# A change to a kernel

A Trainium2 kernel in raw Bass. Each change is traced through the code before it is run; then its result is given, and at the end why.

## The inputs

From the reference program:

~~~python
kernel_name = 'mk_hybrid_d1_jaxref_r4_6a0e86'
~~~

The reference program's inputs, by name, type and shape:

~~~text
L0_attn_a_x: float32 [4, 1024, 256]
L0_attn_a_w_qkv: float32 [768, 256]
L0_attn_a_w_gated: float32 [256, 256]
L0_attn_a_w_proj: float32 [256, 256]
L0_attn_a_gn_weight: float32 [256]
L0_attn_a_gn_bias: float32 [256]
L0_attn_b_time_maa_x: float32 [256]
L0_attn_b_time_maa_wkvrg: float32 [5, 256]
L0_attn_b_tm_w1: float32 [256, 160]
L0_attn_b_tm_w2: float32 [5, 32, 256]
L0_attn_b_time_decay: float32 [256]
L0_attn_b_td_w1: float32 [256, 64]
L0_attn_b_td_w2: float32 [64, 256]
L0_attn_b_time_faaaa: float32 [16, 16]
L0_attn_b_Wr: float32 [256, 256]
L0_attn_b_Wk: float32 [256, 256]
L0_attn_b_Wv: float32 [256, 256]
L0_attn_b_Wg: float32 [256, 256]
L0_attn_b_Wo: float32 [256, 256]
L0_attn_b_ln_w: float32 [256]
L0_attn_b_ln_b: float32 [256]
L0_ffn_Wg: float32 [8, 256]
L0_ffn_bg: float32 [8]
L0_ffn_w1: float32 [8, 512, 256]
L0_ffn_w2: float32 [8, 256, 256]
~~~

## The kernel

This version passes the check below. Parts that the changes do not touch are left out, as marked.

~~~python
from contextlib import ExitStack
import concourse.bass as bass
from concourse import mybir
ALU = mybir.AluOpType
ACT = mybir.ActivationFunctionType
F32 = mybir.dt.float32
BF16 = mybir.dt.bfloat16
AX = mybir.AxisListType.X
P = 128
C = 256
KT = C // P
B, T = 4, 1024
TILES = B * T // P
TPB = T // P
NH, HD = 16, 16
HPT = P // HD
EPS = 1e-5
BANK = 512
def moments(dve, stats, scratch, mean, vare, step, first, n):
    even, odd = stats[:, :, 0:3], stats[:, :, 3:6]
    total, apart, squares = scratch[:, 0, :], scratch[:, 1, :], scratch[:, 2, :]
    dve.tensor_tensor(total, even[:, :, 1], odd[:, :, 1], ALU.add).then_inc(step, 1)
    dve.tensor_tensor(apart, even[:, :, 1], odd[:, :, 1], ALU.subtract).then_inc(step, 1)
    dve.tensor_tensor(squares, even[:, :, 2], odd[:, :, 2], ALU.add).then_inc(step, 1)
    dve.wait_ge(step, first + 1)
    dve.tensor_scalar(mean, total, 0.5, None, ALU.mult).then_inc(step, 1)
    dve.wait_ge(step, first + 2)
    dve.tensor_tensor(apart, apart, apart, ALU.mult).then_inc(step, 1)
    dve.wait_ge(step, first + 3)
    dve.tensor_scalar(squares, squares, 1.0 / n, EPS, ALU.mult, ALU.add).then_inc(step, 1)
    dve.wait_ge(step, first + 6)
    dve.scalar_tensor_tensor(vare, apart, 0.25, squares, ALU.mult, ALU.add).then_inc(step, 1)
MOMENT_STEPS = 7
def retention(nc, d, x, x_loaded, x_stats):
    with ExitStack() as ctx:
        def sb(name, shape, dt=F32):
            return ctx.enter_context(nc.sbuf_tensor("ret_" + name, shape, dt))
        def ps(name, shape):
            return ctx.enter_context(nc.psum_tensor("ret_" + name, shape, F32))
        def sem(name):
            return ctx.enter_context(nc.semaphore("ret_" + name))
        w_qk = sb("w_qk", [P, KT, 2 * C])
        w_v = sb("w_v", [P, KT, C])
        w_gate = sb("w_gate", [P, KT, C])
# ... lines 45 to 47 left out
        ident = sb("ident", [P, P])
# ... lines 49 to 54 left out
        expo = sb("expo", [P, TPB])
        stats = sb("stats", [P, TPB, 6])
        scratch = sb("scratch", [P, 3, TPB])
        mean = sb("mean", [P, TPB])
        vare = sb("vare", [P, TPB])
        rstd = sb("rstd", [P, TPB])
        xn = sb("xn", [P, 2, C])
        xnt = sb("xnt", [P, 2, KT, P])
# ... lines 63 to 89 left out
        ps_xt, ps_v = ps_xv[:, 0:C], ps_xv[:, C:2 * C]
# ... lines 91 to 97 left out
        zeroed = sem("zeroed")
        ln_stats = sem("ln_stats")
        ln_moments = sem("ln_moments")
        ln_rstd = sem("ln_rstd")
        xn_ready = sem("xn_ready")
        xt_in_psum = sem("xt_in_psum")
        xnt_ready = sem("xnt_ready")
# ... lines 105 to 126 left out
        x_added = sem("x_added")
# ... lines 128 to 131 left out
        consts = [(causal[:], d["causal"]), (rope_cos[:, 1:, :], d["rope_cos"][:, 1:, :]),
                  (rope_sin[:, 1:, :], d["rope_sin"][:, 1:, :]), (same_head[:], d["same_head"]),
                  (head_mean[:], d["head_mean"]), (gn_w[:], d["a_gn_w"]), (gn_b[:], d["a_gn_b"]),
                  (w_proj[:], d["a_w_proj"])]
# ... lines 136 to 142 left out
            def _(sp):
                for s in starts_at_one:
                    sp.sem_inc(s, 1)
        with nc.Block() as block:
            @block.sync
            def _(sp):
                for b in range(B):
                    sp.wait_ge(x_loaded, b * 16)
                    sp.dma_start(x[:, b * TPB:(b + 1) * TPB, :], d["x"][:, b * TPB:(b + 1) * TPB, :]) \
                        .then_inc(x_loaded, 16)
                    if b == 0:
                        for tile, array in first_consts:
                            sp.dma_start(tile, array).then_inc(first_consts_loaded, 16)
                        for tile, array in consts:
                            sp.dma_start(tile, array).then_inc(consts_loaded, 16)
                sp.wait_ge(x_loaded, 16 * B)
                sp.wait_ge(first_consts_loaded, 16 * len(first_consts))
                sp.wait_ge(consts_loaded, 16 * len(consts))
            @block.gpsimd
            def _(pool):
                pool.memset(expo[:], -0.5).then_inc(zeroed, 1)
                pool.memset(v_heads[:], 0.0).then_inc(zeroed, 1)
                pool.wait_ge(zeroed, 2)
                def ln_root(b):
                    pool.wait_ge(ln_moments, (b + 1) * MOMENT_STEPS)
                    pool.tensor_tensor(rstd[:], vare[:], expo[:], ALU.pow).then_inc(ln_rstd, 1)
                def sum_rotation(b, c):
                    pool.wait_ge(rope_parts, 1 + (b * TPB + c + 1) * 3)
                    if not (isinstance(b, int) and b == 0 and c < 2):
                        pool.wait_ge(y_in_psum, 1 + b * TPB + c - 1)
                    pool.tensor_tensor(roped[:, c % 2, :], rope_t1[:], rope_t2[:], ALU.add).then_inc(rope_done, 1)
                def sum_state(b, c):
                    pool.wait_ge(state_masked, 1 + b * (TPB - 1) + c + 1)
                    pool.tensor_tensor(state[:], state[:], state_add[:], ALU.add).then_inc(state_ready, 1)
                def gn_inverse_root(b):
                    pool.wait_ge(gn_step, b * GN_STEPS + 9)
                    pool.tensor_tensor(gn_rstd[:], gn_vare[:], expo[:, 0:KT], ALU.pow).then_inc(gn_root, 1)
                def run(b, first, last):
                    for t in range(TPB):
                        sum_rotation(b, t)
                        if t == 0 and not first:
                            sum_state(b - 1, TPB - 2)
                        if t >= 3:
                            sum_state(b, t - 2)
                        if t == 4 and not first:
                            gn_inverse_root(b - 1)
                        if t == TPB - 2 and not last:
                            ln_root(b + 1)
                ln_root(0)
                run(0, True, False)
                with pool.Fori(1, B - 1) as b:
                    run(b, False, False)
                run(B - 1, False, True)
                sum_state(B - 1, TPB - 2)
                gn_inverse_root(B - 1)
# ... lines 198 to 467 left out
                def stats_of_out(b, pair):
                    dve.wait_ge(x_added, b * PAIRS + pair + 1)
                    for n in range(2):
                        def tile(ap):
                            return ap[:, 2 * pair + n:, :][:, bass.ds(b * TPB, 1), :]
                        dve.bn_stats(tile(x_stats), tile(x)).then_inc(x_stats_ready, 1)
# ... lines 474 to 531 left out
NE = 8
DIGIT = (NE - 1).bit_length()
FF = 256
TOPK = 2
TOKENS = TILES * P
UNROLL = 4
NTILES = -(-(TOPK * TILES + NE - 1) // UNROLL) * UNROLL
LAG = 2
# ... lines 540 to 552 stand in the diff
        CHOICES = TOPK * TILES
# ... lines 554 to 560 stand in the diff
# ... lines 561 to 569 left out
        expo = sb("expo", [P, TILES])
        scratch = sb("scratch", [P, 3, TILES])
        mean = sb("mean", [P, TILES])
        vare = sb("vare", [P, TILES])
        rstd = sb("rstd", [P, TILES])
        logits = sb("logits", [P, TILES, NE])
# ... lines 576 to 602 left out
        from_row = sb("from_row", [P, NTILES], mybir.dt.uint32)
        to_row = sb("to_row", [P, NTILES], mybir.dt.uint32)
        passed = sb("passed", [P, NTILES, NE])
# ... lines 606 to 618 stand in the diff
# ... lines 619 to 623 left out
        ps_l = ps("ps_l", [P, BANK])
        ps_h = ps("ps_h", [P, 2, BANK])
# ... lines 626 to 634 stand in the diff
        ln_moments = sem("ln_moments")
        ln_rstd = sem("ln_rstd")
        xn_ready = sem("xn_ready")
# ... lines 638 to 643 stand in the diff
# ... lines 644 to 648 left out
# ... lines 649 to 655 stand in the diff
# ... lines 656 to 661 left out
# ... lines 662 to 672 stand in the diff
                    d["f_w2"][:, :, k, :]) for k in range(KT)]
        def one_pass(ap):
            return ap.bitcast(mybir.dt.float32r)
        consts = [(w_gate, "f_w_gate"), (b_gate, "f_b_gate"), (ident, "ident"), (tri_f, "tri"),
                  (rank_of, "rank_of"), (fills, "fills"), (count_f, "count"), (part_no, "part_no"), (spill, "spill")]
        act_t_in_bank = ps_a[:, 0:C].rearrange("p (k t) -> p k t", k=KT)
# ... lines 679 to 685 stand in the diff
        (TOP1, EQ1, RANK1, BEST1, FIRST, REST, TOP2, EQ2, RANK2, BEST2, SECOND, GAP, CHOSEN,
         RUN, EXCL, SLOT, OVER, TILES_OF, TILES_END, ROW, SHIFT, PLACED, HIT1, POS1, HIT2, POS2,
# ... lines 688 to 694 stand in the diff
                for s in semaphores:
                    pool.sem_clear(s)
        with nc.Block() as block:
            @block.sync
# ... lines 699 to 730 stand in the diff
                pool.memset(ones[:], 1.0).then_inc(constants_ready, 1)
                pool.memset(ones_row[:], 1.0).then_inc(constants_ready, 1)
                pool.memset(expert_f[:], 0.0).then_inc(constants_ready, 1)
                pool.wait_ge(ln_moments, MOMENT_STEPS)
                pool.wait_ge(constants_ready, 4)
# ... lines 736 to 745 stand in the diff
                    pool.wait_ge(partition_numbers, g + 1)
                    pool.tensor_tensor(number[:, group, 1, :], number[:, group, 1, :],
                                       count[:, group].unsqueeze(2).to_broadcast([P, GROUP, NTILES]), ALU.mult) \
# ... lines 749 to 755 stand in the diff
                            pool.wait_ge(xst_in_psum, n - UNROLL + 1)
                        pool.indirect_dma_start(xs[:, n % UNROLL, :], None, xn_rows[:],
                                                bass.IndirectOffsetOnAxis(ap=from_row[:, n:n + 1], axis=0)) \
                            .then_inc(xs_loaded[n % UNROLL], 16)
# ... lines 760 to 764 left out
                for n in range(STEPS):
                    i = n * UNROLL + UNROLL - 1
                    for s in range(TOPK):
                        pool.wait_ge(weighted, n * TOPK + s + 1)
                        if s > 0:
                            pool.wait_ge(pool_x_added, n * TOPK + s)
                        pool.tensor_tensor(x[:, i, :], x[:, i, :], back[:, n % 4, s, UNROLL - 1, :], ALU.add) \
                            .then_inc(pool_x_added, 1)
# ... lines 773 to 784 stand in the diff
                    group = slice(g * GROUP, (g + 1) * GROUP)
                    act.wait_ge(tiles_marked, g + 1)
                    act.activation(number[:, group, 0, :], number[:, group, 1, :], ACT.Copy, scale=part_no[:]) \
# ... lines 788 to 824 left out
                for n in range(STEPS):
                    act.wait_ge(back_loaded[n % 4], (n // 4 + 1) * 16 * TOPK)
                    i = n * UNROLL + UNROLL - 1
                    for s in range(TOPK):
                        returned = back[:, n % 4, s, UNROLL - 1, :]
                        act.activation(returned, returned, ACT.Copy, scale=weight[:, s, i:i + 1]).then_inc(weighted, 1)
# ... lines 831 to 858 stand in the diff
                    mm = pe.matmul(ps_a[:, n * TILES * NE:(n + 1) * TILES * NE], mask[:], chosen[:], start=True, stop=True)
                mm.then_inc(counts_in_psum, 1)
                for g in range(GROUPS):
                    pe.wait_ge(rows_marked, g + 1)
                    pe.wait_ge(choice_numbers, g + 1)
                    for i in range(g * GROUP, (g + 1) * GROUP):
                        mm = pe.matmul(ps_o[:, 0, 0:2 * NTILES], at_row[:, i, :], number[:, i, :, :],
# ... lines 866 to 902 left out
                def turn_of_loop(turn):
# ... lines 904 to 915 left out
                    if last:
                        transpose_act(NTILES - 1, UNROLL - 1)
# ... lines 918 to 924 stand in the diff
# ... lines 925 to 930 left out
            def _(dve):
# ... lines 932 to 938 left out
                dve.wait_ge(consts_loaded, 16 * len(consts))
                dve.tensor_copy(tri[:], tri_f[:]).then_inc(casts_ready, 1)
                dve.tensor_copy(count[:], count_f[:]).then_inc(casts_ready, 1)
                for n in range(STEPS):
# ... lines 943 to 961 stand in the diff
                done(dve.tensor_tensor(hits[:], logits[:], each(top[:, 0, :]), ALU.is_equal))
# ... lines 963 to 1019 left out
                done(dve.tensor_tensor(tile_row[:], place[:], in_tile[:], ALU.subtract))
# ... lines 1021 to 1026 stand in the diff
                        return ap.unsqueeze(dim).to_broadcast([P, GROUP, n])
                    dve.tensor_tensor(number[:, group, 1, :], over_group(count[:, 0:NTILES], NTILES, 1),
# ... lines 1029 to 1034 stand in the diff
                done(dve.tensor_tensor(choice[:], choice_at[:], ps_o[:, 0, 0:NTILES], ALU.add))
# ... lines 1036 to 1097 left out
                with dve.Fori(2, TURNS - 1) as turn:
                    turn_of_loop(turn)
                turn_of_loop(TURNS - 1)
# ... lines 1101 to 1106 stand in the diff
                        for j in range(UNROLL - 1):
                            i = n * UNROLL + j
                            if s > 0:
# ... lines 1110 to 1116 stand in the diff
TC = 512
CT = TC // P
# ... lines 1119 to 1123 left out
def recurrence(nc, d, x, x_stats, name="rec"):
    with ExitStack() as ctx:
        def sb(n, shape, dt=F32):
            return ctx.enter_context(nc.sbuf_tensor(f"{name}_{n}", shape, dt))
        def ps(n, shape):
            return ctx.enter_context(nc.psum_tensor(f"{name}_{n}", shape, F32))
        def sem(n):
            return ctx.enter_context(nc.semaphore(f"{name}_{n}"))
        ident = sb("ident", [P, P])
        v_centre = sb("v_centre", [P, P])
        v_mean = sb("v_mean", [P, P])
        k_to_v = sb("k_to_v", [P, P])
        collect = sb("collect", [P, 4, 32])
        spread_f = sb("spread_f", [P, 4, P])
        spread = sb("spread", [P, 4, P], BF16)
# ... lines 1139 to 1147 left out
        ln_w = sb("ln_w", [P, KT])
# ... lines 1149 to 1160 stand in the diff
        mixed = sb("mixed", [P, 2, KT, TC])
# ... lines 1162 to 1174 left out
        add = [sb(f"add{n}", [P, TC + 1]) for n in range(4)]
# ... lines 1176 to 1182 left out
        gated = sb("gated", [P, KT, TC])
# ... lines 1184 to 1193 stand in the diff
        xt_in_psum = sem("xt_in_psum")
        first_column = sem("first_column")
        xnt_ready = sem("xnt_ready")
# ... lines 1197 to 1224 left out
        gated_ready = sem("gated_ready")
# ... lines 1226 to 1237 stand in the diff
        PARTS = ["x0", "x1", "var_last", "hid0", "hid1", "out0", "w0", "w1", "out1", "v0", "v1", "d", "k0", "k1",
# ... lines 1239 to 1249 left out
            run(B - 1, 1, True, False, False)
# ... lines 1251 to 1256 stand in the diff
                for f in range(NMIX):
                    row = LORA * f % P
                    sp.dma_start(tm_w2[row:row + LORA, f, :], d["b_tm_w2"][LORA * f:LORA * (f + 1), :]) \
                        .then_inc(loaded, 16)
                sp.dma_start(td_w2[0:LORA_D, :], d["b_td_w2"]).then_inc(loaded, 16)
                sp.wait_ge(zeroed, 4)
                with sp.Fori(0, B) as b:
                    for h in range(CPB):
                        sp.wait_ge(v_split, (b * CPB + h + 1) * 5)
                        for part in range(3):
                            for g in range(4):
                                sp.dma_start(v_rows[h][32 * part:32 * part + 32, :, g, :],
                                             v_part[part][32 * g:32 * g + 32, :, :]).then_inc(v_rows_loaded, 16)
# ... lines 1270 to 1283 stand in the diff
                for h in range(CPB):
                    op = pool.memset(wt[h][:, :, 0:1], 1.0)
                op.then_inc(zeroed, 1)
                pool.wait_ge(zeroed, N_ZEROED)
# ... lines 1288 to 1292 left out
                def run(batch, h, scan, maps, first):
                    c = batch * CPB + h
                    for m in range(SCANS):
                        if scan:
# ... lines 1297 to 1300 left out
                                pool.wait_ge(y_in_psum, c * FOURS + (m - READS) // 4 + 1)
# ... lines 1302 to 1310 stand in the diff
                                mix(c + 1, V)
# ... lines 1312 to 1316 left out
                                mix(c + 1, G)
# ... lines 1318 to 1326 stand in the diff
                        act.wait_ge(y_centred, c * KT + k)
                    act.activation(y_raw[:], ps_y[:, k, :], ACT.Copy).then_inc(y_raw_ready, 1)
# ... lines 1329 to 1342 left out
                def run(batch, h, scan, maps, first):
# ... lines 1344 to 1346 left out
                    for m in range(SCANS):
# ... lines 1348 to 1359 left out
                        if not maps:
# ... lines 1361 to 1366 stand in the diff
                            for i in range(2):
                                act.wait_ge(xt_in_psum, nxt * 2 + i + 1)
# ... lines 1369 to 1374 stand in the diff
                        if m == 7:
# ... lines 1376 to 1407 left out
                        if scan and h == 0:
                            act.wait_ge(state_ready, c * SCANS + m + 1)
                            act.activation(carry[:, m:m + 1], state[m % 4][:, TC:TC + 1], ACT.Copy).then_inc(carried, 1)
                halves((run, act.Fori))
                raw(CHUNKS - 1, 1)
                squares(CHUNKS - 1, 1)
# ... lines 1414 to 1422 stand in the diff
# ... lines 1423 to 1462 left out
                def run(batch, h, scan, maps, first):
# ... lines 1464 to 1471 left out
                    for m in range(SCANS):
# ... lines 1473 to 1501 left out
                        if maps:
                            if m == 2:
                                for i in range(2):
# ... lines 1505 to 1510 left out
                                    for t in range(2):
                                        for k in range(KT):
# ... lines 1513 to 1518 stand in the diff
# ... lines 1519 to 1595 left out
                for i in range(2):
                    pe.wait_ge(x_added, (CHUNKS - 1) * 2)
# ... lines 1598 to 1605 stand in the diff
# ... lines 1606 to 1622 left out
                def stats_of_out(c, i):
                    dve.wait_ge(x_added, c * 2 + i + 1)
                    for t in range(2):
                        def tile(ap):
                            return ap[:, 2 * i + t:, :][:, bass.ds(c * CT, 1), :]
                        dve.bn_stats(tile(x_stats), tile(x)).then_inc(x_stats_ready, 1)
# ... lines 1629 to 1635 left out
                def run(batch, h, scan, maps, first):
# ... lines 1637 to 1639 left out
                    for m in range(SCANS):
# ... lines 1641 to 1667 left out
# ... lines 1668 to 1682 stand in the diff
                        if m == 5:
# ... lines 1684 to 1748 left out
    k_to_v = (head[:, None] == vrow_h[None, :]).astype(f)
    collect = np.stack([k_to_v[:, :32] * (vrow_v[:32] == value) for value in range(4)], axis=1).astype(f)
    spread = np.zeros((P, 4, P), f)
    for part in range(3):
# ... lines 1753 to 1765 left out
def _laid_out(i):
    import numpy as np
    i = {k: np.asarray(v) for k, v in i.items()}
    def rows(w):
        return w.reshape(-1, P, w.shape[1]).transpose(1, 0, 2)
# ... lines 1771 to 1780 left out
    out = {
        "x": i["L0_attn_a_x"].reshape(TILES, P, C).transpose(1, 0, 2),
# ... lines 1783 to 1789 stand in the diff
        "b_maa": b["time_maa_wkvrg"][maps].reshape(5, KT, P).transpose(2, 0, 1),
        "b_tm_w1": rows(b["tm_w1"].reshape(C, 5, -1)[:, maps].reshape(C, -1)),
# ... lines 1792 to 1815 left out
def program(nc, d, out):
    xn_rows = nc.dram_tensor("xn_rows", (TOKENS, C), F32, kind="Internal").ap()
    y_rows = nc.dram_tensor("y_rows", (Y_ROWS, C), F32, kind="Internal").ap()
# ... lines 1819 to 1835 stand in the diff
# ... lines 1836 to 1843 left out
~~~

## The check

Each version is built for the chip and then run in the instruction-level simulator with its race detector on. The run must end, and the outputs must be finite and agree with the reference within bounds. A version can fail by a data race, a semaphore race, a deadlock, NaN or inf, wrong values, a read of memory that it has not written, or a refusal by the build. The simulator fills memory that was never written with NaN and refuses most reads of bytes that still belong to an earlier tile.

## Change 1, to the kernel above

~~~diff
--- before.py
+++ after.py
@@ -540,13 +540,13 @@
 PACKS = LAG + UNROLL + 1
 SPILL = TOPK * TOKENS
 Y_ROWS = SPILL + NTILES * P
-def experts(nc, d, x, ln_stats, name, xn_rows, y_rows):
+def experts(nc, d, x, ln_stats, name, xn_rows, y_rows, xs_loaded, ys_stored, new_stats=None, out=None):
     with ExitStack() as ctx:
         def sb(n, shape, dt=F32):
             return ctx.enter_context(nc.sbuf_tensor(f"{name}_{n}", shape, dt))
         def ps(n, shape):
             return ctx.enter_context(nc.psum_tensor(f"{name}_{n}", shape, F32))
-        semaphores = []
+        semaphores = [*xs_loaded, *ys_stored]
         def sem(n):
             semaphores.append(ctx.enter_context(nc.semaphore(f"{name}_{n}")))
             return semaphores[-1]
@@ -554,7 +554,7 @@
         E_COLUMNS = 2 * FF
         w1 = [[sb(f"w1_{part}{k}", [P, NE * E_COLUMNS]) for k in range(KT)] for part in ("high", "low")]
         w2 = [sb(f"w2_{k}", [P, NE * E_COLUMNS]) for k in range(KT)]
-        w_gate = sb("w_gate", [P, KT, NE])
+        w_gate = sb("w_gate", [P, KT, 32])
         b_gate = sb("b_gate", [P, NE])
         ident = sb("ident", [P, P])
         tri_f = sb("tri_f", [P, P])
@@ -606,13 +606,15 @@
         expert_f = sb("expert_f", [P, LAG + NTILES + 1])
         experts_f = sb("experts_f", [P, NTILES // UNROLL])
         experts_of = sb("experts_of", [P, NTILES // UNROLL], mybir.dt.int32)
-        with ExitStack() as routing:
-            def routing_sb(n, shape, dt=F32):
-                return routing.enter_context(nc.sbuf_tensor(f"{name}_{n}", shape, dt))
-            xn = routing_sb("xn", [P, 4, UNROLL, C])
-            xnt = routing_sb("xnt", [P, 2, KT, UNROLL * P])
-            at_row = routing_sb("at_row", [P, CHOICES, P], BF16)
-            number = routing_sb("number", [P, CHOICES, 2, NTILES], BF16)
+        with ExitStack() as stage:
+            def stage_sb(n, shape, dt=F32):
+                return stage.enter_context(nc.sbuf_tensor(f"{name}_{n}", shape, dt))
+            xn = stage_sb("xn", [P, 4, UNROLL, C])
+            xnt = stage_sb("xnt", [P, 4, KT, UNROLL * P])
+            logits_t = stage_sb("logits_t", [P, UNROLL * P])
+        with ExitStack() as stage:
+            at_row = stage_sb("at_row", [P, CHOICES, P], BF16)
+            number = stage_sb("number", [P, CHOICES, 2, NTILES], BF16)
         xs = sb("xs", [P, UNROLL, C])
         xst = sb("xst", [P, 2, 2, KT, P])
         silu_g = sb("silu_g", [P, 2, FF])
@@ -626,9 +628,11 @@
         ps_a = ps("ps_a", [P, BANK])
         ps_o = ps("ps_o", [P, 2, BANK])
         ps_xt = [ps_t, ps_h]
-        weights_loaded = sem("weights_loaded")
-        weights_high = sem("weights_high")
-        weights_split = sem("weights_split")
+        weights_loaded = [sem(f"weights_loaded{n}") for n in range(2 * KT)]
+        first_high = sem("first_high")
+        second_high = sem("second_high")
+        first_split = sem("first_split")
+        second_split = sem("second_split")
         consts_loaded = sem("consts_loaded")
         constants_ready = sem("constants_ready")
         casts_ready = sem("casts_ready")
@@ -638,6 +642,8 @@
         xn_stored = [sem(f"xn_stored{h}") for h in range(4)]
         xt_in_psum = sem("xt_in_psum")
         xnt_ready = sem("xnt_ready")
+        logits_t_in_psum = sem("logits_t_in_psum")
+        logits_t_ready = sem("logits_t_ready")
         logits_in_psum = sem("logits_in_psum")
         logits_ready = sem("logits_ready")
         route_step = sem("route_step")
@@ -649,7 +655,6 @@
         choice_numbers = sem("choice_numbers")
         choices_in_psum = sem("choices_in_psum")
         packing = sem("packing")
-        xs_loaded = [sem(f"xs_loaded{u}") for u in range(UNROLL)]
         xst_in_psum = sem("xst_in_psum")
         xst_high = sem("xst_high")
         xst_ready = sem("xst_ready")
@@ -662,11 +667,12 @@
         y_in_psum = sem("y_in_psum")
         y_half_out = sem("y_half_out")
         ys_ready = sem("ys_ready")
-        ys_stored = [sem(f"ys_stored{u}") for u in range(UNROLL)]
         back_loaded = [sem(f"back_loaded{h}") for h in range(4)]
         x_added = sem("x_added")
         pool_x_added = sem("pool_x_added")
         weighted = sem("weighted")
+        out_stored = sem("out_stored")
+        new_stats_ready = sem("new_stats_ready")
         weights = [(*(w1[part][k][:].rearrange("p (e c) -> p e c", e=NE) for part in range(2)), d["f_w1"][:, :, k, :])
                    for k in range(KT)] + \
                   [(*(w2[k][:].rearrange("p (e s c) -> p e s c", e=NE, s=2)[:, :, part, :] for part in range(2)),
@@ -679,7 +685,7 @@
         def xt_in_bank(u):
             return ps_t[:, u % 2, 0:C].rearrange("p (k t) -> p k t", k=KT)
         STEPS = TILES // UNROLL
-        ROUTE_TURNS = STEPS // 4
+        ROUNDS = STEPS // 4
         TURNS = NTILES // UNROLL
         GROUPS = 4
         GROUP = CHOICES // GROUPS
@@ -688,7 +694,6 @@
          INTEGER, MASKED, IN_TILE, TILE_ROW, TILE_OF, HUNDREDS, CHOICE, SECOND_AT, SPILL_AT, CHOICE_AT, FROM_ROW, TO_ROW,
          SUM, SHARE, SHARE2, PASSED, EXPERT, CLAMP, EXPERTS_OF) = range(1, 46)
         starts_at_one = [xst_ready, act_ready, act_t_ready, ys_ready]
-        starts_at_two = [xt_in_psum, xnt_ready, logits_in_psum]
         with nc.Block() as block:
             @block.gpsimd
             def _(pool):
@@ -699,32 +704,45 @@
             def _(sp):
                 for s in starts_at_one:
                     sp.sem_inc(s, 1)
-                for s in starts_at_two:
-                    sp.sem_inc(s, 2)
         with nc.Block() as block:
             @block.sync
             def _(sp):
                 for tile, n in consts:
                     sp.dma_start(tile[:], d[n]).then_inc(consts_loaded, 16)
-                for _, low, array in weights:
-                    sp.dma_start(low[:], array).then_inc(weights_loaded, 16)
+                def load_weights(n):
+                    _, low, array = weights[n]
+                    sp.dma_start(low[:], array).then_inc(weights_loaded[n], 16)
                 for n in range(STEPS):
+                    if n % 4 == 0:
+                        load_weights(n // 4)
                     sp.wait_ge(xn_ready, n + 1)
                     sp.dma_start(xn_rows.rearrange("(i p) c -> p i c", p=P)[:, n * UNROLL:(n + 1) * UNROLL, :],
                                  xn[:, n % 4, :, :]).then_inc(xn_stored[n % 4], 16)
+                for n in range(KT, len(weights)):
+                    load_weights(n)
                 for u in range(UNROLL):
                     sp.wait_ge(ys_stored[u], 16 * TURNS)
+                def store_out(n):
+                    sp.wait_ge(x_added, TOPK * (UNROLL - 1) * (n + 1))
+                    sp.wait_ge(pool_x_added, TOPK * (n + 1))
+                    if out is not None:
+                        tiles = slice(n * UNROLL, (n + 1) * UNROLL)
+                        sp.dma_start(out[:, tiles, :], x[:, tiles, :]).then_inc(out_stored, 16)
                 for n in range(STEPS):
                     if n >= 4:
-                        sp.wait_ge(x_added, TOPK * (UNROLL - 1) * (n - 3))
-                        sp.wait_ge(pool_x_added, TOPK * (n - 3))
+                        store_out(n - 4)
                     for s in range(TOPK):
                         sp.dma_start(back[:, n % 4, s, :, :],
                                      y_rows[s * TOKENS:(s + 1) * TOKENS, :].rearrange("(i p) c -> p i c", p=P)
                                      [:, n * UNROLL:(n + 1) * UNROLL, :]).then_inc(back_loaded[n % 4], 16)
+                for n in range(STEPS - 4, STEPS):
+                    store_out(n)
+                if out is not None:
+                    sp.wait_ge(out_stored, 16 * STEPS)
                 for h in range(4):
                     sp.wait_ge(back_loaded[h], 16 * TOPK * STEPS // 4)
-                sp.wait_ge(weights_loaded, 16 * len(weights))
+                for loaded in weights_loaded:
+                    sp.wait_ge(loaded, 16)
             @block.gpsimd
             def _(pool):
                 pool.memset(expo[:], -0.5).then_inc(constants_ready, 1)
@@ -736,10 +754,10 @@
                 for g in range(GROUPS):
                     part = slice(g * TILES // GROUPS, (g + 1) * TILES // GROUPS)
                     pool.tensor_tensor(rstd[:, part], vare[:, part], expo[:, part], ALU.pow).then_inc(ln_rstd, 1)
-                for n, (high, low, _) in enumerate(weights):
-                    pool.wait_ge(weights_high, n + 1)
+                for n, (high, low, _) in enumerate(weights[:KT]):
+                    pool.wait_ge(first_high, n + 1)
                     for e in range(NE):
-                        pool.tensor_tensor(one_pass(low[:, e]), low[:, e], high[:, e], ALU.subtract).then_inc(weights_split, 1)
+                        pool.tensor_tensor(one_pass(low[:, e]), low[:, e], high[:, e], ALU.subtract).then_inc(first_split, 1)
                 for g in range(GROUPS):
                     group = slice(g * GROUP, (g + 1) * GROUP)
                     pool.wait_ge(casts_ready, 2)
@@ -749,7 +767,7 @@
                         .then_inc(choice_numbers, 1)
                 pool.wait_ge(route_step, TO_ROW)
                 for h in range(4):
-                    pool.wait_ge(xn_stored[h], 16 * ROUTE_TURNS)
+                    pool.wait_ge(xn_stored[h], 16 * ROUNDS)
                 for n in range(NTILES + 2 * UNROLL):
                     if n < NTILES:
                         if n >= UNROLL:
@@ -773,12 +791,19 @@
                 pool.wait_ge(pool_x_added, STEPS * TOPK)
             @block.scalar
             def _(act):
-                with act.Fori(0, ROUTE_TURNS) as turn:
-                    for h in range(4):
-                        n = turn * 4 + h
-                        act.wait_ge(xt_in_psum, 2 + n + 1)
-                        act.wait_ge(logits_in_psum, 2 + n - 1)
-                        act.activation(xnt[:, h % 2, :, :], ps_xt[h % 2][:], ACT.Copy).then_inc(xnt_ready, 1)
+                for n in range(STEPS):
+                    act.wait_ge(xt_in_psum, n + 1)
+                    if n >= 4:
+                        act.wait_ge(logits_t_in_psum, n // 4)
+                    act.activation(xnt[:, n % 4, :, :], ps_xt[n % 2][:], ACT.Copy).then_inc(xnt_ready, 1)
+                    if n % 4 == 3:
+                        act.wait_ge(logits_t_in_psum, n // 4 + 1)
+                        if n >= 4:
+                            act.wait_ge(logits_in_psum, n // 4)
+                        act.activation(logits_t[:], ps_l[:], ACT.Copy).then_inc(logits_t_ready, 1)
+                for n, (high, low, _) in enumerate(weights[KT:]):
+                    act.wait_ge(weights_loaded[KT + n], 16)
+                    act.activation(one_pass(high[:]), low[:], ACT.Copy).then_inc(second_high, 1)
                 act.wait_ge(route_step, GAP)
                 act.activation(odds[:], gap[:], ACT.Exp).then_inc(odds_ready, 1)
                 for g in range(GROUPS):
@@ -831,28 +856,37 @@
             @block.tensor
             def _(pe):
                 pe.wait_ge(consts_loaded, 16 * len(consts))
-                def transpose_norm(n, h):
+                def transpose_norm(n):
                     pe.wait_ge(xn_ready, n + 1)
-                    pe.wait_ge(xnt_ready, 2 + n - 1)
+                    if n >= 2:
+                        pe.wait_ge(xnt_ready, n - 1)
                     for j in range(UNROLL):
                         for k in range(KT):
-                            mm = pe.transpose(ps_xt[h % 2][:, k, j * P:(j + 1) * P],
-                                              xn[:, h, j, k * P:(k + 1) * P], ident[:])
+                            mm = pe.transpose(ps_xt[n % 2][:, k, j * P:(j + 1) * P],
+                                              xn[:, n % 4, j, k * P:(k + 1) * P], ident[:])
                     mm.then_inc(xt_in_psum, 1)
-                def gate_logits(turn, h):
-                    pe.wait_ge(xnt_ready, 2 + turn * 4 + h + 1)
+                def gate_logits(n):
+                    pe.wait_ge(xnt_ready, 4 * n + 4)
+                    if n >= 1:
+                        pe.wait_ge(logits_t_ready, n)
+                    for k in range(KT):
+                        for h in range(4):
+                            mm = pe.matmul(ps_l[32 * h:32 * h + 32, :], w_gate[:, k, :], xnt[:, h, k, :],
+                                           start=(k == 0), stop=(k == KT - 1))
+                    mm.then_inc(logits_t_in_psum, 1)
+                def transpose_logits(n):
+                    pe.wait_ge(logits_t_ready, n + 1)
                     for j in range(UNROLL):
-                        for k in range(KT):
-                            mm = pe.matmul(ps_l[:, (h * UNROLL + j) * NE:][:, bass.ds(turn * 4 * UNROLL * NE, NE)],
-                                           xnt[:, h % 2, k, j * P:(j + 1) * P], w_gate[:, k, :],
-                                           start=(k == 0), stop=(k == KT - 1))
+                        mm = pe.transpose(ps_o[:, n, j * P:(j + 1) * P], logits_t[:, j * P:(j + 1) * P], ident[:])
                     mm.then_inc(logits_in_psum, 1)
-                with pe.Fori(0, ROUTE_TURNS) as turn:
-                    transpose_norm(turn * 4, 0)
-                    for h in range(1, 4):
-                        transpose_norm(turn * 4 + h, h)
-                        gate_logits(turn, h - 1)
-                    gate_logits(turn, 3)
+                for n in range(STEPS):
+                    transpose_norm(n)
+                    if n % 4 == 0 and n > 0:
+                        gate_logits(n // 4 - 1)
+                    if n % 4 == 2 and n > 2:
+                        transpose_logits(n // 4 - 1)
+                gate_logits(ROUNDS - 1)
+                transpose_logits(ROUNDS - 1)
                 pe.wait_ge(casts_ready, 2)
                 pe.wait_ge(route_step, CHOSEN)
                 for n, mask in enumerate((tri, ones)):
@@ -918,7 +952,8 @@
                         for u in range(UNROLL - LAG, UNROLL):
                             pe.wait_ge(act_t_ready, 1 + turn * UNROLL + u + 1)
                             output(turn * UNROLL + u, u, expert(packed, LAG + u))
-                pe.wait_ge(weights_split, NE * len(weights))
+                pe.wait_ge(first_split, NE * KT)
+                pe.wait_ge(second_split, KT)
                 pe.wait_ge(route_step, EXPERTS_OF)
                 transpose_x(0, 0)
                 transpose_x(1, 1)
@@ -943,19 +978,24 @@
                     dve.wait_ge(ln_rstd, n * GROUPS // STEPS + 1)
                     if n >= 4:
                         dve.wait_ge(xn_stored[n % 4], (n // 4) * 16)
-                        dve.wait_ge(xt_in_psum, 2 + n - 3)
+                        dve.wait_ge(xt_in_psum, n - 3)
                     for j in range(UNROLL):
                         i = n * UNROLL + j
                         op = dve.tensor_scalar(xn[:, n % 4, j, :], x[:, i, :], mean[:, i:i + 1], rstd[:, i:i + 1],
                                                ALU.subtract, ALU.mult)
                     op.then_inc(xn_ready, 1)
-                dve.wait_ge(weights_loaded, 16 * len(weights))
-                for high, low, _ in weights:
-                    dve.tensor_copy(one_pass(high[:]), low[:]).then_inc(weights_high, 1)
+                for n, (high, low, _) in enumerate(weights[:KT]):
+                    dve.wait_ge(weights_loaded[n], 16)
+                    dve.tensor_copy(one_pass(high[:]), low[:]).then_inc(first_high, 1)
                 ranks = rank_of[:].unsqueeze(1).to_broadcast([P, TILES, NE])
-                dve.wait_ge(logits_in_psum, 2 + STEPS)
-                dve.tensor_tensor(logits[:], ps_l[:, 0:TILES * NE].rearrange("p (i e) -> p i e", e=NE),
-                                  b_gate[:].unsqueeze(1).to_broadcast([P, TILES, NE]), ALU.add).then_inc(logits_ready, 1)
+                for n in range(ROUNDS):
+                    dve.wait_ge(logits_in_psum, n + 1)
+                    for h in range(4):
+                        i = (4 * n + h) * UNROLL
+                        op = dve.tensor_tensor(logits[:, i:i + UNROLL, :],
+                                               ps_o[:, n, :].rearrange("p (j r) -> p j r", j=UNROLL)[:, :, 32 * h:32 * h + NE],
+                                               b_gate[:].unsqueeze(1).to_broadcast([P, UNROLL, NE]), ALU.add)
+                op.then_inc(logits_ready, 1)
                 dve.wait_ge(logits_ready, 1)
                 done(dve.tensor_reduce(top[:, 0, :], logits[:], AX, ALU.max))
                 after(TOP1)
@@ -1021,6 +1061,8 @@
                 after(TILE_ROW)
                 done(dve.tensor_scalar(tile_of[:], tile_row[:], 1.0 / P, None, ALU.mult))
                 after(TILE_OF)
+                for h in range(4):
+                    dve.wait_ge(xn_stored[h], 16 * ROUNDS)
                 for g in range(GROUPS):
                     group = slice(g * GROUP, (g + 1) * GROUP)
                     def over_group(ap, n, dim):
@@ -1029,6 +1071,9 @@
                                       over_group(tile_of[:, group], NTILES, 2), ALU.is_equal).then_inc(tiles_marked, 1)
                     dve.tensor_tensor(at_row[:, group, :], over_group(count[:], P, 1),
                                       over_group(in_tile[:, group], P, 2), ALU.is_equal).then_inc(rows_marked, 1)
+                for n, (high, low, _) in enumerate(weights[KT:]):
+                    dve.wait_ge(second_high, n + 1)
+                    dve.tensor_tensor(one_pass(low[:]), low[:], high[:], ALU.subtract).then_inc(second_split, 1)
                 dve.wait_ge(choices_in_psum, 1)
                 done(dve.tensor_scalar(choice_at[:], ps_o[:, 0, NTILES:2 * NTILES], float(P), None, ALU.mult))
                 after(HUNDREDS)
@@ -1101,6 +1146,8 @@
                 act_low(NTILES - 1, UNROLL - 1)
                 for u in range(UNROLL - LAG, UNROLL):
                     y_out(NTILES - UNROLL + u, u)
+                def stats_of_out(i):
+                    dve.bn_stats(new_stats[:, i, :], x[:, i, :]).then_inc(new_stats_ready, 1)
                 for n in range(STEPS):
                     dve.wait_ge(back_loaded[n % 4], (n // 4 + 1) * 16 * TOPK)
                     for s in range(TOPK):
@@ -1110,7 +1157,18 @@
                                 dve.wait_ge(x_added, n * TOPK * (UNROLL - 1) + j + 1)
                             dve.scalar_tensor_tensor(x[:, i, :], back[:, n % 4, s, j, :], weight[:, s, i:i + 1], x[:, i, :],
                                                      ALU.mult, ALU.add).then_inc(x_added, 1)
+                    if new_stats is not None:
+                        for j in range(UNROLL - 1):
+                            dve.wait_ge(x_added, (n * TOPK + TOPK - 1) * (UNROLL - 1) + j + 1)
+                            stats_of_out(n * UNROLL + j)
+                        if n > 0:
+                            dve.wait_ge(pool_x_added, n * TOPK)
+                            stats_of_out(n * UNROLL - 1)
                 dve.wait_ge(x_added, STEPS * TOPK * (UNROLL - 1))
+                if new_stats is not None:
+                    dve.wait_ge(pool_x_added, STEPS * TOPK)
+                    stats_of_out(TILES - 1)
+                    dve.wait_ge(new_stats_ready, TILES)
 NMIX = 5
 LORA = 32
 LORA_D = 64
@@ -1149,12 +1207,11 @@
         ln_b = sb("ln_b", [P, KT])
         eps = sb("eps", [P, 1])
         no_token = sb("no_token", [P, KT, 1])
-        stats = sb("stats", [P, CT, 6])
-        scratch = sb("scratch", [P, 3, CT])
-        mean = sb("mean", [P, CT])
-        vare = sb("vare", [P, CT])
-        expo = sb("expo", [P, CT])
-        rstd = sb("rstd", [P, CT])
+        scratch = sb("scratch", [P, 3, TILES])
+        mean = sb("mean", [P, TILES])
+        vare = sb("vare", [P, TILES])
+        expo = sb("expo", [P, TILES])
+        rstd = sb("rstd", [P, TILES])
         xn = sb("xn", [P, CT, C])
         xnt = sb("xnt", [P, KT, TC + 1])
         sx = sb("sx", [P, KT, TC])
@@ -1184,10 +1241,11 @@
         ps_v = ps("ps_v", [P, 2, BANK])
         ps_y = ps("ps_y", [P, KT, BANK])
         ps_m = ps("ps_m", [P, 4, BANK])
+        ident_loaded = sem("ident_loaded")
         loaded = sem("loaded")
         zeroed = sem("zeroed")
         constants_ready = sem("constants_ready")
-        ln_stats = sem("ln_stats")
+        first_constants = sem("first_constants")
         ln_moments = sem("ln_moments")
         ln_rstd = sem("ln_rstd")
         xn_ready = sem("xn_ready")
@@ -1226,12 +1284,12 @@
         out_in_psum = sem("out_in_psum")
         x_added = sem("x_added")
         x_stats_ready = sem("x_stats_ready")
-        consts = [(ident[:], "ident"), (v_centre[:], "v_centre"), (v_mean[:], "v_mean"), (k_to_v[:], "k_to_v"),
+        consts = [(v_centre[:], "v_centre"), (v_mean[:], "v_mean"), (k_to_v[:], "k_to_v"),
                   (collect[:], "collect"), (spread_f[:], "spread"), (maa_x[:], "b_maa_x"), (maa[:], "b_maa"),
                   (tm_w1[:], "b_tm_w1"), (decay[:], "b_decay"), (td_w1[:], "b_td_w1"), (bonus[:], "b_bonus"),
                   (ln_w[:], "b_ln_w"), (ln_b[:], "b_ln_b")] + [(w_of[f][:], "b_w_" + f) for f in "kvrgo"]
         N_CONSTS = len(consts) + NMIX + 1
-        N_ZEROED = 14
+        N_ZEROED = 12
         W, V, K, R, G = range(NMIX)
         D_HID, D_0, D_1, V_0, V_1, K_0, K_1, R_0, R_1, G_0, G_1 = range(1, 12)
         LINEARS = 11
@@ -1251,6 +1309,7 @@
         with nc.Block() as block:
             @block.sync
             def _(sp):
+                sp.dma_start(ident[:], d["ident"]).then_inc(ident_loaded, 16)
                 for tile, n in consts:
                     sp.dma_start(tile, d[n]).then_inc(loaded, 16)
                 sp.wait_ge(zeroed, 2)
@@ -1270,14 +1329,18 @@
                 sp.wait_ge(v_rows_loaded, 16 * 12 * CHUNKS)
             @block.gpsimd
             def _(pool):
+                pool.memset(expo[:], -0.5).then_inc(first_constants, 1)
+                pool.memset(no_token[:], 0.0).then_inc(first_constants, 1)
+                pool.wait_ge(first_constants, 2)
+                pool.wait_ge(ln_moments, MOMENT_STEPS)
+                for part in (slice(0, CT), slice(CT, TILES)):
+                    pool.tensor_tensor(rstd[:, part], vare[:, part], expo[:, part], ALU.pow).then_inc(ln_rstd, 1)
                 pool.memset(tm_w2[:], 0.0).then_inc(zeroed, 1)
                 pool.memset(td_w2[:], 0.0).then_inc(zeroed, 1)
                 for h in range(CPB):
                     pool.memset(v_rows[h][:], 0.0).then_inc(zeroed, 1)
                 pool.memset(hidden_g[:], 0.0).then_inc(zeroed, 1)
                 pool.memset(hidden_d[:], 0.0).then_inc(zeroed, 1)
-                pool.memset(no_token[:], 0.0).then_inc(zeroed, 1)
-                pool.memset(expo[:], -0.5).then_inc(zeroed, 1)
                 pool.memset(eps[:], EPS).then_inc(zeroed, 1)
                 for n in range(4):
                     pool.memset(add[n][:, 0:1], 0.0).then_inc(zeroed, 1)
@@ -1302,9 +1365,6 @@
                             pool.tensor_tensor(read[m % READS][:], rt[h][:, m // HD, :], state[m % 4][:, 0:TC], ALU.mult) \
                                 .then_inc(read_ready, 1)
                         if maps:
-                            if m == 0:
-                                pool.wait_ge(ln_moments, (c + 2) * MOMENT_STEPS)
-                                pool.tensor_tensor(rstd[:], vare[:], expo[:], ALU.pow).then_inc(ln_rstd, 1)
                             if m == 10:
                                 mix(c + 1, W)
                             if m == 12:
@@ -1318,9 +1378,6 @@
                 halves((run, pool.Fori))
             @block.scalar
             def _(act):
-                act.wait_ge(loaded, 16 * N_CONSTS)
-                act.activation(spread[:], spread_f[:], ACT.Copy).then_inc(constants_ready, 1)
-                act.wait_ge(zeroed, N_ZEROED)
                 def raw(c, k):
                     act.wait_ge(y_in_psum, c * FOURS + (k + 1) * FOURS // KT)
                     if not (isinstance(c, int) and c == 0 and k == 0):
@@ -1361,6 +1418,8 @@
                             continue
                         if m == 2:
                             last = xnt[:, :, TC:TC + 1] if q == 1 else no_token[:]
+                            if not scan:
+                                act.wait_ge(first_constants, 2)
                             act.wait_ge(xt_in_psum, nxt * 2 + 1)
                             act.activation(xnt[:, :, 0:1], last, ACT.Copy).then_inc(first_column, 1)
                             act.wait_ge(first_column, nxt + 1)
@@ -1369,6 +1428,10 @@
                                 act.activation(xnt[:, :, 1 + i * C:1 + (i + 1) * C],
                                                bank(f"x{i}").rearrange("p (k t) -> p k t", k=KT), ACT.Copy) \
                                     .then_inc(xnt_ready, 1)
+                        if m == 3 and not scan:
+                            act.wait_ge(loaded, 16 * N_CONSTS)
+                            act.activation(spread[:], spread_f[:], ACT.Copy).then_inc(constants_ready, 1)
+                            act.wait_ge(zeroed, N_ZEROED)
                         if m == 6:
                             act.wait_ge(hidden_in_psum, nxt * 2 + 1)
                             act.activation(hidden[:], bank("hid0"), ACT.Tanh).then_inc(hidden_ready, 1)
@@ -1414,9 +1477,7 @@
                 root(CHUNKS - 1, 1)
             @block.tensor
             def _(pe):
-                pe.wait_ge(loaded, 16 * N_CONSTS)
-                pe.wait_ge(constants_ready, 1)
-                pe.wait_ge(zeroed, N_ZEROED)
+                pe.wait_ge(ident_loaded, 16)
                 def spread_v(c, h, m, first):
                     if m == 0:
                         pe.wait_ge(v_rows_loaded, (c + 1) * 16 * 12)
@@ -1513,6 +1574,10 @@
                                             mm = pe.transpose(bank(f"x{i}")[:, k * C + t * P:k * C + (t + 1) * P],
                                                               xn[:, 2 * i + t, k * P:(k + 1) * P], ident[:])
                                     mm.then_inc(xt_in_psum, 1)
+                            if m == 3 and not scan:
+                                pe.wait_ge(loaded, 16 * N_CONSTS)
+                                pe.wait_ge(constants_ready, 1)
+                                pe.wait_ge(zeroed, N_ZEROED)
                             if m == 6:
                                 pe.wait_ge(mixed_x_ready, nxt * KT + KT)
                                 if not start:
@@ -1598,8 +1663,7 @@
                     output(CHUNKS - 1, i)
             @block.vector
             def _(dve):
-                dve.wait_ge(loaded, 16 * N_CONSTS)
-                dve.wait_ge(zeroed, N_ZEROED)
+                moments(dve, x_stats, scratch, mean[:], vare[:], ln_moments, 0, C)
                 def add_v(c, h, m, first):
                     if m == 0:
                         dve.wait_ge(linear_out, c * LINEARS + K_1)
@@ -1668,15 +1732,15 @@
                         if not maps:
                             continue
                         if m == 0:
+                            dve.wait_ge(ln_rstd, 2 if scan else 1)
                             for i in range(CT):
-                                dve.bn_stats(stats[:, i, :], x[:, i:, :][:, bass.ds(nxt * CT, 1), :]).then_inc(ln_stats, 1)
-                            dve.wait_ge(ln_stats, (nxt + 1) * CT)
-                            moments(dve, stats, scratch, mean[:], vare[:], ln_moments, nxt * MOMENT_STEPS, C)
-                        if m == 1:
-                            dve.wait_ge(ln_rstd, nxt + 1)
-                            for i in range(CT):
-                                dve.tensor_scalar(xn[:, i, :], x[:, i:, :][:, bass.ds(nxt * CT, 1), :], mean[:, i:i + 1],
-                                                  rstd[:, i:i + 1], ALU.subtract, ALU.mult).then_inc(xn_ready, 1)
+                                def own(ap):
+                                    return ap[:, i:][:, bass.ds(nxt * CT, 1)]
+                                dve.tensor_scalar(xn[:, i, :], x[:, i:, :][:, bass.ds(nxt * CT, 1), :], own(mean), own(rstd),
+                                                  ALU.subtract, ALU.mult).then_inc(xn_ready, 1)
+                        if m == 3 and not scan:
+                            dve.wait_ge(loaded, 16 * N_CONSTS)
+                            dve.wait_ge(zeroed, N_ZEROED)
                         if m == 4:
                             dve.wait_ge(xnt_ready, (nxt + 1) * 2)
                             dve.tensor_tensor(sx[:], xnt[:, :, 0:TC], xnt[:, :, 1:TC + 1], ALU.subtract).then_inc(sx_ready, 1)
@@ -1783,7 +1847,7 @@
         "a_w_qk": rows(w_qkv[:2 * C].T), "a_w_v": rows(w_qkv[2 * C:].T),
         "a_w_gate": rows(i["L0_attn_a_w_gated"].T), "a_w_proj": rows(i["L0_attn_a_w_proj"].T),
         "a_gn_w": column(i["L0_attn_a_gn_weight"]), "a_gn_b": column(i["L0_attn_a_gn_bias"]),
-        "f_w_gate": rows(i["L0_ffn_Wg"].T), "f_b_gate": np.broadcast_to(i["L0_ffn_bg"], (P, NE)),
+        "f_w_gate": np.tile(rows(i["L0_ffn_Wg"].T), 32 // NE), "f_b_gate": np.broadcast_to(i["L0_ffn_bg"], (P, NE)),
         "f_w1": w1.transpose(2, 0, 1).reshape(KT, P, NE, 2 * FF).transpose(1, 2, 0, 3),
         "f_w2": w2.transpose(2, 0, 1).reshape(FF // P, P, NE, C).transpose(1, 2, 0, 3),
         "b_maa_x": column(b["time_maa_x"]),
@@ -1819,17 +1883,13 @@
     with ExitStack() as ctx:
         x = ctx.enter_context(nc.sbuf_tensor("x", [P, TILES, C], F32))
         x_loaded = ctx.enter_context(nc.semaphore("x_loaded"))
-        out_stored = ctx.enter_context(nc.semaphore("out_stored"))
+        xs_loaded, ys_stored = ([ctx.enter_context(nc.semaphore(f"{n}{u}")) for u in range(UNROLL)]
+                                for n in ("xs_loaded", "ys_stored"))
         x_stats = ctx.enter_context(nc.sbuf_tensor("x_stats", [P, TILES, 6], F32))
         retention(nc, d, x, x_loaded, x_stats)
-        experts(nc, d, x, x_stats, "ffn1", xn_rows, y_rows)
+        experts(nc, d, x, x_stats, "ffn1", xn_rows, y_rows, xs_loaded, ys_stored, new_stats=x_stats)
         recurrence(nc, d, x, x_stats)
-        experts(nc, d, x, x_stats, "ffn2", xn_rows, y_rows)
-        with nc.Block() as block:
-            @block.sync
-            def _(sp):
-                sp.dma_start(out, x[:]).then_inc(out_stored, 16)
-                sp.wait_ge(out_stored, 16)
+        experts(nc, d, x, x_stats, "ffn2", xn_rows, y_rows, xs_loaded, ys_stored, out=out)
 def kernel(**inputs):
     import numpy as np
     import concourse.bacc as bacc
~~~

### Trace

1. Hunks in order.
 - `experts` takes `xs_loaded`, `ys_stored`, `new_stats` and `out`; the shared semaphores join the cleared list.
 - `w_gate` becomes [P, KT, 32].
 - Two `stage` scopes replace `routing`: `xn`, `xnt` (4 slots) and `logits_t`, then `at_row` and `number` over the same bytes.
 - Weight semaphores are split per DMA and into first/second; two `logits_t` semaphores appear and the start-at-two increments go.
 - SP spreads the weight loads and stores `out` per step.
 - Pool splits w1; ACT and DVE split w2.
 - The gate becomes four 32-column matmuls into `ps_l`, an ACT copy and transposes into `ps_o`.
 - DVE assembles logits, waits for `xn_stored` and writes new `x_stats`.
 - `recurrence` takes moments once from `x_stats`, and its constant waits move to m == 3.
 - The host tiles `f_w_gate`; `program` drops its final store.

2. Scopes. `stage_sb` closes over the name `stage`, which the second `with` rebinds, so `at_row` enters the open stack. Sizes: `xn` 16384 + `xnt` 4·2·512·4 = 16384 + `logits_t` 2048 = 34816 bytes. `at_row` is 64·128·2 = 16384 and, with NTILES = 72, `number` is 64·2·72·2 = 18432, again 34816. The old scope held 59392, so this peak falls; `w_gate` adds 192 bytes.

3. Are `xn`, `xnt` or `logits_t` still in use when DVE writes `at_row`? DVE waited for `logits_in_psum` 2, set by the last `transpose_logits(1)`. It follows `gate_logits(1)` and all norm transposes on PE, whose matmuls complete in program order by the Trainium skill's TensorE page. The DMA reads are covered by `dve.wait_ge(xn_stored[h], 16 * ROUNDS)`: slot h is stored at steps h and h+4, 32 = 16·2. ACT and Pool write `number` only after `tiles_marked` and `partition_numbers`. Gathers into `xs` wait for route step TO_ROW, beyond `choices_in_psum`. The overlay is ordered.

4. Gate pipeline, STEPS = 8, ROUNDS = 2.
 - PE n = 0 and 1 transpose freely; n = 2 waits for `xnt_ready` 1, n = 3 for 2, n = 4 for 3. Bank pair 0 was last filled at n = 2, so count 3 is its copy.
 - After n = 4, `gate_logits(0)` waits for `xnt_ready` 4, given by ACT n = 3, which waits for nothing later first.
 - ACT then waits for `logits_t_in_psum` 1 and copies. PE n = 5 needs 4, n = 6 needs 5; `transpose_logits(0)` needs `logits_t_ready` 1.
 - ACT n = 4 rewrites `xnt` slot 0 after `logits_t_in_psum` 1, so its readers are done.
 - At the end ACT n = 7 gives `xnt_ready` 8; `gate_logits(1)` also needs `logits_t_ready` 1. ACT waits for `logits_t_in_psum` 2 and `logits_in_psum` 1, both reachable.
 DVE step 4 needs `xt_in_psum` 1 and `xn_stored[0]` 16. No cycle exists.

5. Does interleaving k and h break accumulation? With k outer, four starts hit one bank at partitions 0, 32, 64 and 96. The Trainium skill's PSUM page clears per bank and written 32-partition quadrant, so each group keeps its own bits. All 128 rows of `ps_l` are written because the gate is tiled 32 // 8 = 4 times; no NaN reaches the transpose.

6. Index of logits. Column t = j·128 + p of slot h belongs to tile (4n+h)·4 + j. After the transpose, `ps_o[p, n, j·128 + 32h + e]` holds it; DVE reads `32 * h:32 * h + NE` into i = (4n+h)·4. For n = 1, h = 3, i = 28 and tiles 28 to 31 match. DVE reads bank 0 while PE may write bank 1: different banks. The choice matmuls into `ps_o[:, 0]` come after DVE's `rows_marked`.

7. Weights. SP issues load 0 at n = 0, load 1 at n = 4, then 2 and 3. Each has its own semaphore and full-16 wait. DVE copies w1 to high, Pool subtracts 8·2 = 16 times; PE waits for `NE * KT` = 16. ACT copies w2 high after `weights_loaded[KT + n]`; DVE subtracts after `second_high`, and PE waits for 2. ACT's wait depends only on SP, which depends on `xn_ready`, so the later `odds` step is reached. Operands lie in SBUF.

8. Tail. x_added rises by 6 per step. Stats of tile j wait for (2n+1)·3 + j + 1, the s = 1 addition of that tile. Pool's tile of step n-1 waits for `pool_x_added` 2n; the last waits for 16. Overwriting `x_stats` follows the moments, whose readers were waited out. `store_out(n-4)` keeps both waits guarding `back`; the final four stores drain, then 16·8 is awaited. SP waits once for the total, so the shared `out_stored` is unambiguous. Reused `xs_loaded` and `ys_stored` are cleared in an earlier Block; SP waits out `ys_stored`. The lines waiting for the last gathers are left out.

9. Recurrence moments. `x_stats` is written with `new_stats_ready` TILES awaited in the earlier Block. Seven increments meet Pool's `MOMENT_STEPS`; `expo` has `first_constants` 2. Rstd part one covers columns 0 to 3 = chunk 0; `2 if scan else 1` covers the rest. `own` at nxt = 7, i = 3 reads 3 + 28 = 31, in bounds. Can moving normalisation from m 1 to m 0 overwrite `xn` in use? The previous pass waited at m 4 for `xnt_ready`, which follows both transposes, so the slot is free.

10. Constants. PE transposes need `ident_loaded`; ACT needs `no_token`, guarded by `first_constants` 2. Zeroed count: 2 + 2 + 2 + 1 + 4 + 1 = 12, and SP's waits for 2 and 4 still name the same memsets. ACT at m 3 sets `constants_ready` after PE's m 2 transposes; PE waits for it at m 3. ident left `consts`, so N_CONSTS follows. Left-out code at m below 3 in the prologue cannot be checked.

11. Forecast: the riskiest access is `at_row` over `xn`, closed by `dve.wait_ge(xn_stored[h], 16 * ROUNDS)` with `logits_in_psum` 2. The remaining doubt is unseen lines, semaphore supply and the register-offset scalar operand. A pass is expected.

Verdict before the run: it passes the check (chance of passing: 78 in 100).

### Result

The version deadlocked.

~~~text
DeadlockException: Deadlock detected!
simulate(): machine quiescent with 15 timeline(s) still parked — deadlock:
  The program has branches, so an instruction said to be still to come may never run.
  Core 0: PL is stuck at I-10937 (DMACopy, kernel.py:781): it waits for descriptor-ring space: Sem105 is 208 and must be >= 496.
  Core 0: SP is stuck at I-10388 (EventSemaphore, just before kernel.py:73
~~~

## Trying a fix

PL, at line 781 in the left-out end of Pool's gather loop (likely the scatter), waits for descriptor-ring space: `Sem105` is 208, wanted 496. SP's line is cut. With NTILES 72 and UNROLL 4, TURNS is 18, so each ring semaphore gains 18·16 = 288 per `experts` call, and 496 - 208 = 288. The ring bookkeeping evidently counts 18 + 13 completions, while the semaphore holds the second call's 13. The change passes the same `xs_loaded` and `ys_stored` to both calls, and `semaphores = [*xs_loaded, *ys_stored]` clears them again before ffn2. A repair can give each call semaphores whose count in the ring bookkeeping starts with their value. Two sets made in `program` do that, keep ffn1's counts intact and leave absolute waits such as `16 * TURNS` right; dropping the clear would break those waits.

~~~diff
--- before.py
+++ after.py
@@ -1884,11 +1884,12 @@
         x = ctx.enter_context(nc.sbuf_tensor("x", [P, TILES, C], F32))
         x_loaded = ctx.enter_context(nc.semaphore("x_loaded"))
-        xs_loaded, ys_stored = ([ctx.enter_context(nc.semaphore(f"{n}{u}")) for u in range(UNROLL)]
-                                for n in ("xs_loaded", "ys_stored"))
+        xs_loaded1, ys_stored1, xs_loaded2, ys_stored2 = (
+            [ctx.enter_context(nc.semaphore(f"{n}_{u}")) for u in range(UNROLL)]
+            for n in ("xs_loaded1", "ys_stored1", "xs_loaded2", "ys_stored2"))
         x_stats = ctx.enter_context(nc.sbuf_tensor("x_stats", [P, TILES, 6], F32))
         retention(nc, d, x, x_loaded, x_stats)
-        experts(nc, d, x, x_stats, "ffn1", xn_rows, y_rows, xs_loaded, ys_stored, new_stats=x_stats)
+        experts(nc, d, x, x_stats, "ffn1", xn_rows, y_rows, xs_loaded1, ys_stored1, new_stats=x_stats)
         recurrence(nc, d, x, x_stats)
-        experts(nc, d, x, x_stats, "ffn2", xn_rows, y_rows, xs_loaded, ys_stored, out=out)
+        experts(nc, d, x, x_stats, "ffn2", xn_rows, y_rows, xs_loaded2, ys_stored2, out=out)
 def kernel(**inputs):
     import numpy as np
~~~

Each set is cleared once, before its first DMA, so the wait that asked for 496 should ask for 208, and any ring wait on a ffn1 DMA still finds up to 288. The new cost is eight more semaphores held through all four phases; the supply should bear it. The run had already reached the second call, so little remains unseen: the end of ffn2, the per-step stores of `out` and the comparison of values. A pass is likely. Chance of passing: 83 in 100.

The patched version passed the check.

The run confirms that one semaphore set per `experts` call ends the deadlock; it was not run on a chip. The patch cures the fault: no ring count now crosses a clear. It gives up sharing one set between the calls and holds eight more semaphores. The clear of each set before its first DMA remains. That line 781 is the scatter was a guess at left-out lines.

## Why change 1 failed

The deciding rule comes from the message: Pool's wait for descriptor-ring space needs an absolute value of a semaphore. By the numbers, that target counts the completions of both `experts` calls and ignores a clear between them.

Before the change, each call made its own `xs_loaded` and `ys_stored`, so every handle was cleared before its own first DMA, and no handle was cleared again and fed by a second call. Whether a chip's ring wait counts this way is left open here.

The trace in hindsight. Step 8 went wrong. It closed "Reused `xs_loaded` and `ys_stored` are cleared in an earlier Block" by looking only at the kernel's own waits, and assumed that a cleared semaphore starts afresh for everything that counts on it. The Pool queue's ring-space waits were never visited, although the Trainium skill's DMA page says that SWDGE descriptors live in rings in an SBUF carveout.

The printed code was enough to raise the question: a semaphore fed by Pool DMAs in `ffn1`, cleared by `pool.sem_clear(s)`, then fed again in `ffn2`.

Step 11 ranked the `at_row` overlay as the riskiest access and listed "semaphore supply" as a doubt, not the clear of a reused DMA semaphore. The recounted sizes in step 2, the gate counts in step 4 and the zeroed count in step 10 hold.

To carry over. When a change shares Pool DMA semaphores between two layers and clears them between, check every absolute count that rests on them, the descriptor-ring waits included, not only the `wait_ge` lines in the kernel.
